# A change to a kernel

A Trainium2 kernel in Tile. Each change is traced through the code before it is run; then its result is given, and at the end why.

## The inputs

The reference program's inputs, by name, type and shape:

~~~text
x: float32 [4, 1024, 256]
ctx_1024: float32 [4, 77, 256]
mask_BxS2_ik1: int32 [4, 77]
g_xattn: float32 [2]
g_ffn: float32 [2]
L0_ffn_gate_w: float32 [8, 256]
L0_ffn_gate_b: float32 [8]
L0_ffn_w1: float32 [8, 256, 256]
L0_ffn_b1: float32 [8, 256]
L0_ffn_w3: float32 [8, 256, 256]
L0_ffn_b3: float32 [8, 256]
L0_ffn_w2: float32 [8, 256, 256]
L0_ffn_b2: float32 [8, 256]
L0_ffn_ws1: float32 [512, 256]
L0_ffn_bs1: float32 [512]
L0_ffn_ws3: float32 [512, 256]
L0_ffn_bs3: float32 [512]
L0_ffn_ws2: float32 [256, 512]
L0_ffn_bs2: float32 [256]
L1_xattn_Wq: float32 [256, 16]
L1_xattn_bq: float32 [16]
L1_xattn_Wk: float32 [256, 16]
L1_xattn_bk: float32 [16]
L1_xattn_Wv: float32 [256, 16]
L1_xattn_bv: float32 [16]
L1_xattn_Wo: float32 [256, 256]
L1_xattn_bo: float32 [256]
L1_ffn_w_gate: int32 [768, 256]
L1_ffn_w_up: int32 [768, 256]
L1_ffn_w_down: int32 [256, 768]
~~~

## The kernel

This version passes the check below. Parts that the changes do not touch are left out, as marked.

~~~python
from collections import deque
from contextlib import ExitStack, nullcontext
import concourse.bass as bass
import concourse.tile as tile
from concourse import mybir
from concourse._compat import with_exitstack
from concourse.masks import make_identity
F32 = mybir.dt.float32
F32R = mybir.dt.float32r
I32 = mybir.dt.int32
U32 = mybir.dt.uint32
AF = mybir.ActivationFunctionType
ALU = mybir.AluOpType
AX = mybir.AxisListType
PSUM = bass.MemoryType.PSUM
P = 128
B, S, D = 4, 1024, 256
SK = 77
DC = D // P
NT = S // P
BLK = 512
TB = BLK // P
NB = S // BLK
E = 8
SH = 2
EI = 256
IC = EI // P
FG = 3
DH = 16
HEADS = D // DH
TS = 256
TT = TS // P
NTILES = (2 * B * S + E * (TS - 1)) // TS
CAPR = B * S + TS
W = D + 2 * E
FAR = 16384.0
ROWS = E * CAPR + E * TS
NEG = -1.0e10
BIG = 3.0e38
UPPER_HALF = 0xFFFFF000
@with_exitstack
def kernel_body(
    ctx: ExitStack,
    tc: tile.TileContext,
    x: bass.AP,
    context: bass.AP,
    mask: bass.AP,
    g_xattn: bass.AP,
# ... lines 49 to 75 left out
):
    nc = tc.nc
    const = ctx.enter_context(tc.tile_pool(name="const", bufs=1))
    xp = ctx.enter_context(tc.tile_pool(name="x", bufs=1))
    wp = ctx.enter_context(tc.tile_pool(name="weights", bufs=1))
    big = ctx.enter_context(tc.tile_pool(name="big", bufs=6))
    xnp = ctx.enter_context(tc.tile_pool(name="xn", bufs=3))
    work = ctx.enter_context(tc.tile_pool(name="work", bufs=7))
    small = ctx.enter_context(tc.tile_pool(name="small", bufs=2))
    ps_up = ctx.enter_context(tc.tile_pool(name="ps_up", bufs=4, space=PSUM))
    ps_dn = ctx.enter_context(tc.tile_pool(name="ps_dn", bufs=2, space=PSUM))
    ps_tp = ctx.enter_context(tc.tile_pool(name="ps_tp", bufs=2, space=PSUM))
    ident = const.tile([P, P], F32, name="ident")
    make_identity(nc, ident)
    xs = [xp.tile([P, NT, D], F32, tag=f"x{b}", name=f"x{b}") for b in range(B)]
    x_v = x.rearrange("b (p t) d -> b p t d", p=P)
    out_v = out.rearrange("b (p t) d -> b p t d", p=P)
    cv = const.tile([SK, B, D], F32, name="cv")
    mask_i = const.tile([SK, B], I32, name="mask_i")
    tg_in = const.tile([P, 4], F32, name="tg_in")
    gw = const.tile([P, DC, E], F32, name="gw")
    gb = const.tile([E, 1], F32, name="gb")
    nc.sync.dma_start(xs[0][:, : NT // 2], x_v[0][:, : NT // 2])
    nc.scalar.dma_start(cv, context.rearrange("b k d -> k b d"))
    nc.sync.dma_start(xs[0][:, NT // 2 :], x_v[0][:, NT // 2 :])
    nc.scalar.dma_start(mask_i, mask.rearrange("b k -> k b"))
    nc.scalar.dma_start(tg_in[:, 0:2], g_xattn.partition_broadcast(P))
# ... lines 103 to 105 left out
    for b in range(1, B):
        nc.sync.dma_start(xs[b], x_v[b])
    b13 = const.tile([P, 2, E, IC], F32, name="b13")
    bs13 = const.tile([P, 2, SH, IC], F32, name="bs13")
    for i, (r, sh) in enumerate(((b1, bs1), (b3, bs3))):
        nc.scalar.dma_start(bs13[:, i], sh)
        nc.scalar.dma_start(b13[:, i], r)
    b2_sb = const.tile([E + 1, D], F32, name="b2_sb")
    nc.scalar.dma_start(b2_sb[:E], b2)
    nc.scalar.dma_start(b2_sb[E : E + 1], bs2)
    ws1_sb, ws3_sb, ws2_sb = [], [], []
    for g in range(SH):
        for sb, src, n in zip((ws1_sb, ws3_sb, ws2_sb), (ws1, ws3, ws2), ("ws1", "ws3", "ws2")):
            t = wp.tile([P, 2, EI], F32, tag=f"{n}_{g}", name=f"{n}_{g}")
            nc.sync.dma_start(t, src[:, g])
            sb.append(t)
    wq_sb = const.tile([P, DC, DH], F32, name="wq_sb")
    wk_sb = const.tile([P, DC, DH], F32, name="wk_sb")
    wv_sb = const.tile([P, DC, DH], F32, name="wv_sb")
    bqkv = const.tile([DH, 3], F32, name="bqkv")
    for i, (t, w, bias) in enumerate(((wq_sb, wq, bq), (wk_sb, wk, bk), (wv_sb, wv, bv))):
        nc.sync.dma_start(t, w)
        nc.sync.dma_start(bqkv[:, i : i + 1], bias)
    wo_sb = work.tile([P, DC, D], F32, tag="t2k", name="wo_sb")
    nc.sync.dma_start(wo_sb, wo)
    bo_sb = const.tile([1, D], F32, name="bo_sb")
    nc.sync.dma_start(bo_sb, bo)
    mhalf = const.tile([P, TB], F32, name="mhalf")
    nc.vector.memset(mhalf, -0.5)
    order = const.tile([P, 1, E], F32, name="order")
    for e in range(E):
        nc.vector.memset(order[:, :, e : e + 1], float(E - e))
    upper = const.tile([P, P], F32, name="upper")
    nc.gpsimd.memset(upper, 1.0)
    nc.gpsimd.affine_select(
        out=upper, in_=upper, pattern=[[1, P]], compare_op=ALU.is_gt, fill=0.0, base=0,
        channel_multiplier=-1,
    )
    ones_sq = const.tile([P, P], F32, name="ones_sq")
    nc.vector.memset(ones_sq, 1.0)
    carry = const.tile([P, 1, E], F32, name="carry0")
    for e in range(E):
        nc.vector.memset(carry[:, :, e : e + 1], float(e * (CAPR // P)))
    steps = const.tile([P, 1, B * S // TS], F32, name="steps")
    nc.gpsimd.iota(
        steps, pattern=[[0, 1], [TS, B * S // TS]], base=0, channel_multiplier=0,
        allow_small_or_imprecise_dtypes=True,
    )
    numbers = const.tile([P, NTILES, 1], F32, name="numbers")
    nc.gpsimd.iota(
        numbers, pattern=[[1, NTILES], [0, 1]], base=0, channel_multiplier=0,
        allow_small_or_imprecise_dtypes=True,
    )
    zero_row = const.tile([P, 1, W], F32, name="zero_row")
    nc.vector.memset(zero_row, 0.0)
    zero = zero_row.to_broadcast([P, TT, W])
    token = const.tile([P, B, NT, 1], F32, name="token")
    nc.gpsimd.iota(
        token, pattern=[[S, B], [1, NT], [0, 1]], base=-int(FAR), channel_multiplier=NT,
        allow_small_or_imprecise_dtypes=True,
# ... lines 166 to 168 left out
    def disjoint(key, ins):
        tc.declare_no_dep(ins.ins, group=key, reason="rows of their own")
        tc.add_to_no_dep_group(key, ins.ins)
    def zero_rest():
        for i in range(E):
            rows = slice(E * CAPR + i * TS, E * CAPR + (i + 1) * TS)
            disjoint("xg", nc.sync.dma_start(
                xg[rows].rearrange("(p tt) d -> p tt d", tt=TT), zero
            ))
    tg = const.tile([P, 4], F32, name="tg")
    nc.scalar.activation(tg, tg_in, AF.Tanh)
    tg_x0, tg_x1, tg_f0, tg_f1 = (tg[:, i : i + 1] for i in range(4))
    m01 = const.tile([SK, B], F32, name="m01")
    nc.vector.tensor_scalar(m01, mask_i, 0.0, None, ALU.not_equal)
    neg = const.tile([SK, B], F32, name="neg")
    nc.vector.tensor_scalar(neg, m01, 1.0, -NEG, ALU.subtract, ALU.mult)
    cT = const.tile([P, DC, B * SK], F32, name="cT")
    def context_T():
        for dc in range(DC):
            pt = ps_tp.tile([P, BLK], F32, tag="tp", name=f"pt_c{dc}")
            for b in range(B):
                nc.tensor.transpose(
                    pt[:, b * SK : (b + 1) * SK],
                    cv[:, b, dc * P : (dc + 1) * P],
                    ident[:SK, :SK],
                )
            nc.vector.tensor_copy(cT[:, dc], pt[:, : B * SK])
    dense, aside = deque(), deque()
    spare = [0.0]
    def fill(us):
        spare[0] += us
        while dense and spare[0] >= dense[0][0] / 2:
            cost, work_item = dense.popleft()
            spare[0] -= cost
            work_item()
        if not dense:
            spare[0] = 0.0
    def slot(us, n=2):
        fill(us)
        for _ in range(min(n, len(aside))):
            aside.popleft()()
    def drain():
        while dense:
            dense.popleft()[1]()
        spare[0] = 0.0
    rows, later = {}, {}
    def stats(b, blk, name):
        mv = small.tile([P, TB, 2], F32, tag="mv", name=f"mv_{name}{b}_{blk}", bufs=6)
        for tt in range(TB):
            st = small.tile([P, 6], F32, tag="st", name=f"st_{name}{b}_{blk}_{tt}", bufs=4)
            nc.vector.bn_stats(st, xs[b][:, blk * TB + tt])
            nc.vector.bn_aggr(mv[:, tt], st)
        ve = small.tile([P, TB], F32, tag="ve", name=f"ve_{name}{b}_{blk}")
        nc.gpsimd.tensor_scalar(ve, mv[:, :, 1], 1e-5, None, ALU.add)
        rs = small.tile([P, TB], F32, tag="rs", name=f"rs_{name}{b}_{blk}", bufs=6)
        nc.gpsimd.tensor_tensor(rs, ve, mhalf, ALU.pow)
        nb = small.tile([P, TB], F32, tag="nb", name=f"nb_{name}{b}_{blk}", bufs=6)
        nc.gpsimd.tensor_tensor(nb, mv[:, :, 0], rs, ALU.mult)
        nc.gpsimd.tensor_scalar(nb, nb, -1.0, None, ALU.mult)
        return rs, nb
    def normalized(b, blk, name, rs, nb):
        if name == "b" and blk == 0:
            rows[b] = xnp.tile([P, NT, W], F32, tag="rows", name=f"rows{b}", bufs=2)
        if name in "cd" and blk == 0:
            later[name, b] = xnp.tile([P, NT, W], F32, tag="rows", name=f"xn_{name}{b}", bufs=2)
        xns = []
        for tt in range(TB):
            if name == "b":
                xn = rows[b][:, blk * TB + tt, :D]
            elif name in "cd":
                xn = later[name, b][:, blk * TB + tt, :D]
            else:
                xn = xnp.tile([P, D], F32, tag="xn", name=f"xn_{name}{b}_{blk}_{tt}", bufs=6)
            nc.scalar.activation(
                xn, xs[b][:, blk * TB + tt], AF.Identity,
                bias=nb[:, tt : tt + 1], scale=rs[:, tt : tt + 1],
            )
            xns.append(xn)
        return xns
    def turned(xns, name):
        pts = [ps_tp.tile([P, BLK], F32, tag="tp", name=f"pt_{name}_{dc}") for dc in range(DC)]
        for tt in range(TB):
            for dc in range(DC):
                nc.tensor.transpose(
                    pts[dc][:, tt * P : (tt + 1) * P], xns[tt][:, dc * P : (dc + 1) * P], ident
                )
        return pts
    def transposed(b, name):
        t = big.tile([P, NB, DC, BLK], F32, tag="big", name=f"xnT_{name}{b}")
        return [t[:, blk] for blk in range(NB)]
    blocks = [(b, blk) for b in range(B) for blk in range(NB)]
    xnTs, xns_a, xns_b, xns_c, xns_d = {}, {}, {}, {}, {}
    xnT_a, score, prob, probT, ln = {}, {}, {}, {}, {}
    xns = {"a": xns_a, "b": xns_b, "c": xns_c, "d": xns_d}
    def ln1(name, n):
        ln[name, n] = stats(*blocks[n], name)
    def ln2(name, n):
        xns[name][n] = normalized(*blocks[n], name, *ln.pop((name, n)))
    def a2(n):
        b, blk = blocks[n]
        if blk == 0:
            xnT_a[b] = transposed(b, "a")
        pts = turned(xns_a.pop(n), f"a{n}")
        nc.scalar.copy(xnT_a[b][blk][:, 0], pts[0])
        nc.vector.tensor_copy(xnT_a[b][blk][:, 1], pts[1])
    def a3(n):
        b, blk = blocks[n]
        scT = ps_up.tile([P, BLK], F32, tag="up", name=f"scT{n}")
        for dc in range(DC):
            nc.tensor.matmul(
                scT[:SK],
                lhsT=cT[:, dc, b * SK : (b + 1) * SK],
                rhs=xnT_a[b][blk][:, dc],
                start=(dc == 0),
                stop=(dc == DC - 1),
            )
        score[n] = work.tile([SK, BLK], F32, tag="t2k", name=f"scs{n}")
        nc.scalar.activation(
            score[n], scT[:SK], AF.Identity, bias=neg[:, b : b + 1], scale=m01[:, b : b + 1]
        )
    def a4(n):
        scs = score.pop(n)
        sc = ps_tp.tile([P, BLK], F32, tag="tp", name=f"sc{n}")
        for tt in range(TB):
            nc.tensor.transpose(
                sc[:, tt * SK : (tt + 1) * SK], scs[:, tt * P : (tt + 1) * P], ident[:SK, :SK]
            )
        nmx = small.tile([P, TB], F32, tag="nmx", name=f"nmx{n}")
        nc.vector.tensor_reduce(
            nmx,
            sc[:, : TB * SK].rearrange("p (t k) -> p t k", k=SK),
            AX.X,
            ALU.max,
            negate=True,
        )
        pr = work.tile([P, TB, SK], F32, tag="pr", name=f"pr{n}", bufs=2)
        sm = small.tile([P, TB], F32, tag="sm", name=f"sm{n}", bufs=4)
        for tt in range(TB):
            nc.scalar.activation(
                pr[:, tt],
                sc[:, tt * SK : (tt + 1) * SK],
                AF.Exp,
                bias=nmx[:, tt : tt + 1],
                accum_out=sm[:, tt : tt + 1],
            )
        prob[n] = pr, sm
    def a5(n):
        pr, sm = prob.pop(n)
        pt = ps_tp.tile([P, BLK], F32, tag="tp", name=f"pt_p{n}")
        for tt in range(TB):
            nc.tensor.transpose(pt[:SK, tt * P : (tt + 1) * P], pr[:, tt], ident)
        prT = work.tile([SK, BLK], F32, tag="gT", name=f"prT{n}", bufs=3)
        nc.vector.tensor_copy(prT, pt[:SK])
        probT[n] = prT, sm
    def a6(n):
        b, blk = blocks[n]
        prT, sm = probT.pop(n)
        rr = small.tile([P, TB], F32, tag="rr", name=f"rr{n}", bufs=2)
        nc.vector.reciprocal(rr, sm)
        nc.vector.tensor_scalar(rr, rr, tg_x0, None, ALU.mult)
        for t in range(blk * TB, (blk + 1) * TB, 2):
            o = ps_dn.tile([P, 2, D], F32, tag="dn", name=f"pv{n}_{t}")
            for j in range(2):
                tt = t + j - blk * TB
                nc.tensor.matmul(
                    o[:, j], lhsT=prT[:, tt * P : (tt + 1) * P], rhs=cv[:, b],
                    start=True, stop=True,
                )
            for j in range(2):
                tt = t + j - blk * TB
                nc.vector.scalar_tensor_tensor(
                    xs[b][:, t + j], o[:, j], rr[:, tt : tt + 1], xs[b][:, t + j],
                    ALU.mult, ALU.add,
                )
    gates = []
    logits = {}
    def b2_(n):
        b, blk = blocks[n]
        if blk == 0:
            xnTs[b] = transposed(b, "b")
        pts = turned(xns_b[n], f"b{n}")
        nc.scalar.copy(xnTs[b][blk][:, 0], pts[0])
        nc.vector.tensor_copy(xnTs[b][blk][:, 1], pts[1])
    def b3_(n):
        b, blk = blocks[n]
        plT = ps_up.tile([P, BLK], F32, tag="up", name=f"plT{n}")
        for dc in range(DC):
            nc.tensor.matmul(
                plT[:E], lhsT=gw[:, dc], rhs=xnTs[b][blk][:, dc],
                start=(dc == 0), stop=(dc == DC - 1),
            )
        lgT = work.tile([E, BLK], F32, tag="gT", name=f"lgT{n}", bufs=3)
        nc.scalar.activation(lgT, plT[:E], AF.Identity, bias=gb)
        logits[n] = lgT
    def b4_(n):
        b, blk = blocks[n]
        lgT = logits.pop(n)
        pl = ps_dn.tile([P, TB, E], F32, tag="dn", name=f"pl{n}")
        for tt in range(TB):
            nc.tensor.transpose(pl[:, tt], lgT[:, tt * P : (tt + 1) * P], ident[:E, :E])
        if blk == 0:
            logits[b, "lg"] = small.tile([P, NT, E], F32, tag="r_lg", name=f"r_lg{b}")
        nc.vector.tensor_copy(logits[b, "lg"][:, blk * TB : (blk + 1) * TB], pl)
    ranked, weighed = {}, {}
    def routing(b):
        nonlocal carry
        def new(n, shape=(P, NT, E)):
            return small.tile(list(shape), F32, tag=f"r_{n}", name=f"r_{n}{b}", bufs=1)
        def wide(a):
            return a.to_broadcast([P, NT, E])
        lg = logits.pop((b, "lg"))
        hot = small.tile([P, 2, NT, E], F32, tag="hot", name=f"hot{b}")
# ... lines 381 to 406 left out
        carry = const.tile([P, 1, E], F32, name=f"carry{b + 1}")
# ... lines 408 to 412 left out
    def weights(b):
        acc, s2, hot = ranked[b]
        ex = weighed.pop(b)
        def wide(a):
            return a.to_broadcast([P, NT, E])
        def new(n, shape=(P, NT, E)):
            return small.tile(list(shape), F32, tag=f"r_{n}", name=f"r_{n}{b}", bufs=1)
# ... lines 420 to 424 left out
        g = const.tile([P, NT, E + 1], F32, name=f"gate{b}")
# ... lines 426 to 432 left out
    def ranks(b):
        acc, s2, hot = ranked.pop(b)
        rank = ps_dn.tile([P, D], F32, tag="dn", name=f"rank{b}")
        flat = "p t e -> p (t e)"
        nc.tensor.matmul(
            rank[:, : NT * E], lhsT=upper, rhs=acc[:, 4:].rearrange(flat), start=True, stop=False
        )
        nc.tensor.matmul(
            rank[:, : NT * E], lhsT=ones_sq, rhs=s2.rearrange(flat), start=False, stop=True
        )
        at = small.tile([P, 2, NT, E], F32, tag="r_at", name=f"r_at{b}", bufs=1)
        for k in range(2):
            nc.vector.tensor_mul(
                at[:, k], hot[:, k], rank[:, : NT * E].rearrange("p (t e) -> p t e", e=E)
            )
        place_f = small.tile([P, 2, NT, 1], F32, tag="place_f", name=f"place_f{b}")
        nc.vector.tensor_reduce(place_f, at, AX.X, ALU.add)
        place = small.tile([P, 2, NT, 1], I32, tag="place", name=f"place{b}")
        nc.vector.tensor_copy(place, place_f)
        def scatter(t, k):
            disjoint("xg", nc.gpsimd.indirect_dma_start(
                out=xg,
                out_offset=bass.IndirectOffsetOnAxis(ap=place[:, k, t], axis=0),
                in_=rows[b][:, t],
                in_offset=None,
            ))
        for t in range(NT):
            for k in range(2):
                aside.append(lambda t=t, k=k: scatter(t, k))
    tiles = {}
    def tile_table():
        pc = ps_dn.tile([P, D], F32, tag="dn", name="ends")
        nc.tensor.matmul(pc[:, :E], lhsT=ones_sq, rhs=carry[:, 0], start=True, stop=True)
        ends_i = const.tile([P, E], I32, name="ends_i")
        nc.vector.tensor_copy(ends_i, pc[:, :E])
        cnt = const.tile([P, E, 1], F32, name="cnt")
# ... lines 469 to 472 left out
        more = small.tile([P, E, B * S // TS], F32, tag="tbl", name="more", bufs=2)
# ... lines 474 to 476 left out
        need = const.tile([P, E, 1], F32, name="need")
        nc.vector.tensor_reduce(need, more, AX.X, ALU.add)
        end = const.tile([P, 1, E], F32, name="end")
# ... lines 480 to 484 left out
        past = small.tile([P, NTILES, E], F32, tag="tbl", name="past", bufs=2)
# ... lines 486 to 488 left out
        ej = const.tile([P, NTILES, 1], F32, name="ej")
        nc.vector.tensor_reduce(ej, past, AX.X, ALU.add)
        of = small.tile([P, NTILES, E], F32, tag="tbl", name="of", bufs=2)
        nc.vector.tensor_mul(of, past, need.rearrange("p e o -> p o e").to_broadcast(wide))
        tb = const.tile([P, NTILES, 1], F32, name="tb")
        nc.vector.tensor_reduce(tb, of, AX.X, ALU.add)
        row = const.tile([P, NTILES, 1], F32, name="row")
# ... lines 496 to 498 left out
        table = const.tile([P, NTILES, 2], I32, name="table")
        nc.vector.tensor_copy(table[:, :, 0:1], row)
        nc.vector.tensor_scalar(table[:, :, 1:2], ej, float(E - 1), None, ALU.min)
        tiles.update(table=table)
# ... lines 503 to 510 left out
        own4 = const.tile([P, NTILES, 1, E], F32, name="own")
        own = own4[:, :, 0]
        last = const.tile([P, 1, E], F32, name="last")
        nc.vector.tensor_scalar(last, order, -1.0, float(E), ALU.mult, ALU.add)
        nc.vector.tensor_tensor(own, last.to_broadcast(wide), ej.to_broadcast(wide), ALU.is_equal)
        bt = const.tile([P, 2, IC, NTILES, 1], F32, name="bt")
        for i in range(2):
            for ic in range(IC):
                of = small.tile([P, NTILES, E], F32, tag="tbl", name=f"of{i}_{ic}", bufs=2)
# ... lines 520 to 524 left out
        tiles.update(bt=bt, own=own4)
    begun = []
    def tile_load(j):
        with tc.issue_after(begun[-2].ins) if len(begun) > 1 else nullcontext():
            return tile_load_now(j)
    def tile_load_now(j):
        table = tiles["table"]
        row = nc.sync.value_load(table[0:1, j, 0:1], min_val=0, max_val=ROWS - TS)
        t = big.tile([P, TT * W + 6 * EI], F32, tag="big", name=f"rows_and_weights{j}")
        xr = t[:, : TT * W].rearrange("p (tt d) -> p tt d", tt=TT)
        w = t[:, TT * W :].rearrange("p (i c n) -> p i c n", i=3, n=EI)
        nc.sync.dma_start(xr, xg[bass.ds(row, TS)].rearrange("(p tt) d -> p tt d", tt=TT))
        e = nc.sync.value_load(table[0:1, j, 1:2], min_val=0, max_val=E - 1)
        for i, src in enumerate((w1, w3, w2)):
            ins = nc.sync.dma_start(w[:, i : i + 1], src[:, bass.ds(e, 1)])
        begun.append(ins)
        return xr, [w[:, i] for i in range(3)]
    def tile_places(j, xr):
        each = small.tile([P, TT, 2, E], F32, tag="each", name=f"each{j}", bufs=3)
        nc.vector.tensor_mul(
            each,
            xr[:, :, D:].rearrange("p tt (w e) -> p tt w e", w=2),
            tiles["own"][:, j : j + 1].to_broadcast([P, TT, 2, E]),
        )
        at = small.tile([P, TT, 2], F32, tag="rowat", name=f"rowat{j}", bufs=4)
        nc.vector.tensor_reduce(at, each, AX.X, ALU.add)
        place = small.tile([P, TT], I32, tag="rowplace", name=f"rowplace{j}", bufs=4)
        nc.vector.tensor_scalar(place, at[:, :, 1], FAR, None, ALU.add)
        return at, place
    def tile_transposed(j, xr):
        pt = ps_tp.tile([P, DC, TS], F32, tag="tp", name=f"pt_r{j}")
        for dc in range(DC):
            for tt in range(TT):
                nc.tensor.transpose(
                    pt[:, dc, tt * P : (tt + 1) * P], xr[:, tt, dc * P : (dc + 1) * P], ident
                )
        xrT = work.tile([P, DC, TS], F32, tag="t2k", name=f"xrT{j}")
        nc.vector.tensor_copy(xrT, pt)
        return xrT
    def tile_up(j, xrT, w):
        bt = tiles["bt"]
        ps = []
        for n, wa in (("pa", w[0]), ("pc", w[1])):
            o = ps_up.tile([P, IC, TS], F32, tag="up", name=f"{n}_r{j}")
# ... lines 569 to 578 left out
        hr = work.tile([P, IC, TS], F32, tag="t2k", name=f"hr{j}")
        for ic in range(IC):
            s = work.tile([P, TS], F32, tag="sr", bufs=3, name=f"sr{j}_{ic}")
# ... lines 582 to 586 left out
    def tile_down(j, hr, w, at, place):
        o = ps_dn.tile([P, TT, D], F32, tag="dn", name=f"y_r{j}")
        for tt in range(TT):
# ... lines 590 to 597 left out
        y = work.tile([P, TT, D], F32, tag="t2k", name=f"yr{j}")
        for tt in range(TT):
            nc.scalar.activation(y[:, tt], o[:, tt], AF.Identity, scale=at[:, tt, 0:1])
        for tt in range(TT):
            disjoint("yg", nc.gpsimd.indirect_dma_start(
                out=yg,
                out_offset=bass.IndirectOffsetOnAxis(ap=place[:, tt : tt + 1], axis=0),
                in_=y[:, tt],
                in_offset=None,
                bounds_check=2 * B * S - 1,
                oob_is_err=False,
            ))
    def routed():
        ahead = 4
        loaded = [tile_load(j) for j in range(ahead)]
        xrT = tile_transposed(0, loaded[0][0])
        behind = None
        for j in range(NTILES):
            if j + ahead < NTILES:
                loaded.append(tile_load(j + ahead))
            xr, w = loaded[j]
            if j + 1 < NTILES:
                nxt = tile_transposed(j + 1, loaded[j + 1][0])
            at = tile_places(j, xr)
            hr = tile_up(j, xrT, w)
            xrT = nxt
            if behind is not None:
                tile_down(*behind)
            behind = (j, hr, w, *at)
        tile_down(*behind)
    def combine(b):
        for k in range(2):
            place = slice((k * B + b) * S, (k * B + b + 1) * S)
            for blk in range(NB):
                ts = slice(blk * TB, (blk + 1) * TB)
                nc.gpsimd.dma_start(
                    xs[b][:, ts],
                    yg[place].rearrange("(p t) d -> p t d", p=P)[:, ts],
                    accum_op=ALU.add,
                )
    hTs = {}
    def shared_up(n):
        b, blk = blocks[n]
        hTs[n] = []
        for g in range(SH):
            for ic in range(IC):
                ps = {}
                def first(g=g, ic=ic, ps=ps):
                    if ic == 0:
                        hTs[n].append(
                            work.tile([P, IC, BLK], F32, tag="hT", name=f"hT{n}_{g}", bufs=6)
                        )
                    ps["a"] = product("pa_s", ws1_sb[g], g, ic)
                def second(g=g, ic=ic, ps=ps):
                    pc = product("pc_s", ws3_sb[g], g, ic)
                    s = work.tile([P, BLK], F32, tag="t2k", name=f"s_s{n}_{g}_{ic}")
                    nc.scalar.activation(s, ps["a"], AF.Silu, bias=bs13[:, 0, g, ic : ic + 1])
                    nc.vector.scalar_tensor_tensor(
                        hTs[n][g][:, ic], pc, bs13[:, 1, g, ic : ic + 1], s, ALU.add, ALU.mult
                    )
                def product(name, w, g, ic):
                    o = ps_up.tile([P, BLK], F32, tag="up", name=f"{name}{n}_{g}_{ic}")
                    for dc in range(DC):
                        nc.tensor.matmul(
                            o,
                            lhsT=w[:, dc, ic * P : (ic + 1) * P],
                            rhs=xnTs[b][blk][:, dc],
                            start=(dc == 0),
                            stop=(dc == DC - 1),
                        )
                    return o
                dense.append((1.72, first))
                dense.append((1.72, second))
    def shared_down(n):
        b, blk = blocks[n]
        gTs = []
        def turn_gates():
            pt = ps_tp.tile([P, BLK], F32, tag="tp", name=f"pt_g{n}")
            for tt in range(TB):
                nc.tensor.transpose(
                    pt[: E + 1, tt * P : (tt + 1) * P], gates[b][:, blk * TB + tt], ident
                )
            gT = work.tile([E + 1, BLK], F32, tag="gT", name=f"gT{n}", bufs=3)
            nc.vector.tensor_copy(gT, pt[: E + 1])
            gTs.append(gT)
        def down(h):
            o = ps_dn.tile([P, 2, D], F32, tag="dn", name=f"y_s{n}_{h}")
            for j in range(2):
                cols = slice((2 * h + j) * P, (2 * h + j + 1) * P)
                nc.tensor.matmul(o[:, j], lhsT=gTs[0][:, cols], rhs=b2_sb, start=True, stop=False)
                for i in range(SH * IC):
                    nc.tensor.matmul(
                        o[:, j],
                        lhsT=hTs[n][i // IC][:, i % IC, cols],
                        rhs=ws2_sb[i // IC][:, i % IC],
                        start=False,
                        stop=(i == SH * IC - 1),
                    )
            t = blk * TB + 2 * h
            nc.vector.scalar_tensor_tensor(
                xs[b][:, t : t + 2], o, tg_f0, xs[b][:, t : t + 2], ALU.mult, ALU.add
            )
        dense.append((0.5, turn_gates))
        for h in range(TB // 2):
            dense.append((4.3, lambda h=h: down(h)))
    vT = const.tile([DH, B * SK], F32, name="vT")
    keys = const.tile([P, DC, B * SK], F32, name="keys")
    key_bias = const.tile([SK, B], F32, name="key_bias")
    wos = const.tile([DH, D], F32, name="wos")
    pT = const.tile([SK + 1, S], F32, name="pT")
    vw = [const.tile([SK + 1, D], F32, name=f"vw{i}") for i in range(2)]
    isd = 1.0 / float(DH) ** 0.5
    def attention1_setup():
        kT = work.tile([P, BLK], F32, tag="t2k", name="kT")
        for i, (w, to) in enumerate(((wk_sb, kT[:DH, : B * SK]), (wv_sb, vT))):
            o = ps_up.tile([P, BLK], F32, tag="up", name=f"pkv{i}")
            for dc in range(DC):
                nc.tensor.matmul(
                    o[:DH, : B * SK], lhsT=w[:, dc], rhs=cT[:, dc],
                    start=(dc == 0), stop=(dc == DC - 1),
                )
            nc.vector.tensor_scalar(
                to, o[:DH, : B * SK], bqkv[:, i + 1 : i + 2], None, ALU.add
            )
        o = ps_tp.tile([P, BLK], F32, tag="tp", name="pt_wq")
        for dc in range(DC):
            nc.tensor.transpose(o[:DH, dc * P : (dc + 1) * P], wq_sb[:, dc], ident)
        wqT = work.tile([P, BLK], F32, tag="t2k", name="wqT")
        nc.vector.tensor_copy(wqT[:DH, :D], o[:DH, :D])
        for dc in range(DC):
            o = ps_up.tile([P, BLK], F32, tag="up", name=f"pkeys{dc}")
            nc.tensor.matmul(
                o[:, : B * SK], lhsT=wqT[:DH, dc * P : (dc + 1) * P], rhs=kT[:DH, : B * SK],
                start=True, stop=True,
            )
            nc.vector.tensor_scalar(keys[:, dc], o[:, : B * SK], isd, None, ALU.mult)
        o = ps_dn.tile([P, D], F32, tag="dn", name="pkb")
        for b in range(B):
            nc.tensor.matmul(
                o[:SK, b : b + 1], lhsT=kT[:DH, b * SK : (b + 1) * SK], rhs=bqkv[:, 0:1],
                start=True, stop=True,
            )
        nc.vector.tensor_scalar(key_bias, o[:SK, :B], isd, None, ALU.mult)
        pick = const.tile([P, DH], F32, name="pick")
        nc.vector.tensor_reduce(pick, ident.rearrange("p (h d) -> p d h", d=DH), AX.X, ALU.add)
        o = ps_dn.tile([P, D], F32, tag="dn", name="pwos")
        for dc in range(DC):
            nc.tensor.matmul(
                o[:DH], lhsT=pick, rhs=wo_sb[:, dc], start=(dc == 0), stop=(dc == DC - 1)
            )
        nc.vector.tensor_copy(wos, o[:DH])
        bo_tg = work.tile([P, BLK], F32, tag="t2k", name="bo_tg")
        nc.vector.tensor_scalar(bo_tg[:1, :D], bo_sb, tg_x1[0:1], None, ALU.mult)
        nc.vector.memset(pT[SK // 32 * 32 :], 1.0)
        for v in vw:
            nc.sync.dma_start(v[SK:], bo_tg[:1, :D])
    xnT_c, mxs, vws, halved = {}, {}, {}, {}
    def c2(n):
        b, blk = blocks[n]
        if blk == 0:
            xnT_c[n], xnT_c[n + 1] = transposed(b, "c")
        pts = turned(xns_c.pop(n), f"c{n}")
        nc.scalar.copy(xnT_c[n][:, 0], pts[0])
        nc.vector.tensor_copy(xnT_c[n][:, 1], pts[1])
    def c4(n):
        b, blk = blocks[n]
        xnT = xnT_c.pop(n)
        if blk == 0:
            mxs[b] = small.tile([SK, NB], F32, tag="mx2", name=f"mx2_{b}")
        sc = ps_up.tile([P, BLK], F32, tag="up", name=f"sq{n}")
        for dc in range(DC):
            nc.tensor.matmul(
                sc[:SK], lhsT=keys[:, dc, b * SK : (b + 1) * SK], rhs=xnT[:, dc],
                start=(dc == 0), stop=(dc == DC - 1),
            )
        half = pT[:SK, blk * BLK : (blk + 1) * BLK]
        nc.scalar.activation(half, sc[:SK], AF.Identity, bias=key_bias[:, b : b + 1])
        nc.vector.reduce_max(mxs[b][:, blk : blk + 1], half, axis=AX.X)
    def c5(b):
        nmx = small.tile([SK, 1], F32, tag="nmx2", name=f"nmx2_{b}")
        nc.vector.tensor_reduce(nmx, mxs.pop(b), AX.X, ALU.max, negate=True)
        sm2 = small.tile([SK, NB], F32, tag="sm2", name=f"sm2_{b}")
        for blk in range(NB):
            half = pT[:SK, blk * BLK : (blk + 1) * BLK]
            nc.scalar.activation(
                half, half, AF.Exp, bias=nmx, accum_out=sm2[:, blk : blk + 1]
            )
        rs2 = small.tile([SK, 1], F32, tag="rs2", name=f"rs2_{b}")
        nc.vector.reduce_sum(rs2, sm2, axis=AX.X)
        nc.vector.reciprocal(rs2, rs2)
        nc.vector.tensor_mul(rs2, rs2, tg_x1[:SK])
        vws[b] = rs2
    def c6(b):
        pv = ps_up.tile([P, D], F32, tag="up", name=f"pvw{b}")
        nc.tensor.matmul(
            pv[:SK], lhsT=vT[:, b * SK : (b + 1) * SK], rhs=wos, start=True, stop=True
        )
        nc.vector.tensor_scalar(vw[b % 2][:SK], pv[:SK], vws[b], None, ALU.mult)
    def c7(b, t):
        o = ps_tp.tile([P, 2, D], F32, tag="tp", name=f"pc{b}_{t}")
        for j in range(2):
            nc.tensor.matmul(
                o[:, j], lhsT=pT[:, (t + j) * P : (t + j + 1) * P], rhs=vw[b % 2],
                start=True, stop=True,
            )
        nc.vector.tensor_add(xs[b][:, t : t + 2], o, xs[b][:, t : t + 2])
    wg_sb, wu_sb, wd_sb = {}, {}, {}
    SCALE = 1.0 / 127.0
    tg_f1s = const.tile([P, 1], F32, name="tg_f1s")
    def dequantize(g):
        for sb, src, place in (
            (wg_sb, wg_int, "ws1"), (wu_sb, wu_int, "ws3"), (wd_sb, wd_int, "ws2")
        ):
            i = work.tile([P, 2, EI], I32, tag="t2k", name=f"{place}_int{g}")
            nc.sync.dma_start(i, src[:, g])
            sb[g] = wp.tile([P, 2, EI], F32R, tag=f"{place}_{g}", name=f"{place}_last{g}")
            nc.vector.tensor_copy(sb[g], i)
    def halves(value, cut, upper, rest):
        nc.vector.tensor_scalar(
            cut.bitcast(U32), value.bitcast(U32), UPPER_HALF, None, ALU.bitwise_and
        )
        nc.scalar.copy(upper, cut)
        nc.gpsimd.tensor_tensor(rest, value, cut, ALU.subtract)
    def d2(n):
        pts = turned(xns_d.pop(n), f"d{n}")
        xp = big.tile([P, DC, 2, BLK], F32R, tag="big", name=f"xp{n}")
        for dc in range(DC):
            x4 = work.tile([P, BLK], F32, tag="t2k", name=f"x4_{n}_{dc}")
            nc.scalar.copy(x4, pts[dc])
            xm = work.tile([P, BLK], F32, tag="t2k", name=f"xm{n}_{dc}")
            halves(x4, xm, xp[:, dc, 0], xp[:, dc, 1])
        halved[n] = xp
    GO = (2, 0, 1)
    late, casts = deque(), []
    def last_layer(n):
        b, blk = blocks[n]
        ys = []
        def up(i):
            g, cols = GO[i // IC], slice(i % IC * P, (i % IC + 1) * P)
            pa = ps_up.tile([P, BLK], F32, tag="up", name=f"pa_f{n}_{i}")
            pc = ps_up.tile([P, BLK], F32, tag="up", name=f"pc_f{n}_{i}")
            for o, w in ((pa, wg_sb[g]), (pc, wu_sb[g])):
                for dc in range(DC):
                    for part in range(2):
                        nc.tensor.matmul(
                            o, lhsT=w[:, dc, cols], rhs=halved[n][:, dc, part],
                            start=(dc == 0 and part == 0), stop=(dc == DC - 1 and part == 1),
                        )
            s = work.tile([P, BLK], F32, tag="t2k", name=f"s_f{n}_{i}")
            nc.scalar.activation(s, pa, AF.Silu, scale=SCALE)
            h = work.tile([P, BLK], F32, tag="t2k", name=f"h_f{n}_{i}")
            nc.vector.scalar_tensor_tensor(h, pc, SCALE, s, ALU.mult, ALU.mult)
            hm = work.tile([P, BLK], F32, tag="t2k", name=f"hm_f{n}_{i}")
            hh = work.tile([P, 2, BLK], F32R, tag="hT", name=f"hh{n}_{i}", bufs=6)
            nc.vector.tensor_scalar(
                hm.bitcast(U32), h.bitcast(U32), UPPER_HALF, None, ALU.bitwise_and
            )
            nc.gpsimd.tensor_tensor(hh[:, 1], h, hm, ALU.subtract)
            if casts:
                casts.pop()()
            casts.append(lambda: nc.scalar.copy(hh[:, 0], hm))
            halved[n, i] = hh
        def down(i):
            if i == 0:
                for dc in range(DC):
                    ys.append(ps_dn.tile([P, BLK], F32, tag="dn", name=f"yT_f{n}_{dc}"))
            hh = halved.pop((n, i))
            if i == FG * IC - 1 and casts and n == len(blocks) - 1:
                casts.pop()()
            for dc, y in enumerate(ys):
                for part in range(2):
                    nc.tensor.matmul(
                        y,
                        lhsT=wd_sb[GO[i // IC]][:, i % IC, dc * P : (dc + 1) * P],
                        rhs=hh[:, part],
                        start=(i == 0 and part == 0),
                        stop=(i == FG * IC - 1 and part == 1),
                    )
            if i == FG * IC - 1:
                for dc in range(DC):
                    t = work.tile([P, BLK], F32, tag="t2k", name=f"yT{n}_{dc}")
                    nc.scalar.activation(t, ys[dc], AF.Identity, scale=tg_f1s)
                    ys[dc] = t
        def back(half):
            pt = ps_tp.tile([P, 2, D], F32, tag="tp", name=f"pt_y{n}_{half}")
            for j in range(2):
                tt = 2 * half + j
                for dc in range(DC):
                    nc.tensor.transpose(
                        pt[:, j, dc * P : (dc + 1) * P], ys[dc][:, tt * P : (tt + 1) * P], ident
                    )
            ts = slice(blk * TB + 2 * half, blk * TB + 2 * half + 2)
            nc.vector.tensor_add(xs[b][:, ts], pt, xs[b][:, ts])
            if half == 1:
                ts = slice(blk * TB, (blk + 1) * TB)
                nc.sync.dma_start(out_v[b][:, ts], xs[b][:, ts])
        n_ic, behind = FG * IC, 2
        for i in range(n_ic):
            dense.append((1.9, lambda i=i: up(i)))
            for _ in range(min(len(late), 1 if i < behind else 2)):
                dense.append(late.popleft())
            if i >= behind:
                dense.append((0.95, lambda i=i: down(i - behind)))
        for i in range(n_ic - behind, n_ic):
            late.append((0.95, lambda i=i: down(i)))
        late.append((0.6, lambda: back(0)))
        late.append((0.6, lambda: back(1)))
    def first_attention():
        us = 1.75
        for n in (0, 1):
            ln1("a", n)
        ln2("a", 0)
        context_T()
        a2(0)
        ln2("a", 1)
        a3(0)
        ln1("a", 2)
        a2(1)
        a3(1)
        a4(0)
        ln2("a", 2)
        a4(1)
        a5(0)
        a2(2)
        a6(0)
        ln1("b", 0)
        a5(1)
        a3(2)
        a6(1)
        ln1("b", 1)
        a4(2)
        ln2("b", 0)
        ln1("a", 3)
        a5(2)
        a6(2)
        ln1("b", 2)
        ln2("a", 3)
        zero_rest()
        rounds = [(3, 0), (4, 1), (5, 2), (6, 3), (7, 4, 5), (None, 6), (None, 7)]
        for r, (n, *ms) in enumerate(rounds):
            a = n is not None
            more = rounds[r + 1] if r + 1 < len(rounds) else ()
            if a:
                a2(n)
                slot(us)
                a3(n)
                slot(us)
            for i, m in enumerate(ms):
                b2_(m)
                shared_up(m)
                slot(us)
                if a and i == 0:
                    a4(n)
                slot(us)
                b3_(m)
                slot(us)
                if a and i == 0:
                    a5(n)
                b4_(m)
                slot(us)
                if m % NB == NB - 1:
                    routing(m // NB)
                    slot(us)
            if a:
                a6(n)
                ln1("b", n)
                slot(us)
            for m in ms:
                if m % NB == NB - 1:
                    b = m // NB
                    weights(b)
                    slot(us)
                    ranks(b)
                    slot(us)
                    for blk in range(NB):
                        shared_down(b * NB + blk)
            for m in more[1:]:
                ln2("b", m)
            if a and n + 1 < len(blocks):
                ln1("a", n + 1)
                slot(us)
                ln2("a", n + 1)
            slot(us)
    def second_attention(b):
        us = 2.9
        n0 = b * NB
        if b + 1 < B:
            combine(b + 1)
        for step in (c2, c4):
            for n in (n0, n0 + 1):
                step(n)
                slot(us)
        c5(b)
        slot(us)
        if b + 1 < B:
            ln1("c", n0 + 2)
        c6(b)
        slot(us)
        if b + 1 < B:
            ln1("c", n0 + 3)
        slot(us / 2)
        for t in range(0, NT, 2):
            c7(b, t)
            if t == NT // 2 - 2:
                ln1("d", n0)
            slot(us / 2)
        ln1("d", n0 + 1)
        ln2("d", n0)
        slot(us)
        d2(n0)
        slot(us)
        ln2("d", n0 + 1)
        slot(us)
        d2(n0 + 1)
        if b + 1 < B:
            ln2("c", n0 + 2)
            ln2("c", n0 + 3)
    engines = {mybir.EngineType.PE, mybir.EngineType.Activation, mybir.EngineType.DVE}
    with tc.manual_schedule(engines=engines):
        first_attention()
        tile_table()
        attention1_setup()
        slot(12.0)
        routed()
        combine(0)
        dequantize(GO[0])
        nc.vector.tensor_scalar(tg_f1s, tg_f1, SCALE, None, ALU.mult)
        slot(20.0)
        for n in range(NB):
            ln1("c", n)
            slot(3.0)
        for n in range(NB):
            ln2("c", n)
        for b in range(B):
            second_attention(b)
            if b == 0:
                drain()
                for g in GO[1:]:
                    dequantize(g)
            for blk in range(NB):
                last_layer(b * NB + blk)
        dense.extend(late)
        drain()
def _in_major(w, groups):
    n = w.shape[0] // groups
    return w.reshape(groups, n, 2, 128).transpose(3, 0, 2, 1)
def _hidden_major(w, groups):
    return w.reshape(w.shape[0], groups, 2, 128).transpose(3, 1, 2, 0)
def _per_hidden(v, groups):
    return v.reshape(groups, 2, 128).transpose(2, 0, 1)
def kernel(**inputs):
# ... lines 1049 to 1055 left out
    laid = {
        "x": i["x"],
        "context": i["ctx_1024"],
        "mask": i["mask_BxS2_ik1"],
        "g_xattn": i["g_xattn"],
# ... lines 1061 to 1089 left out
    for name, a in laid.items():
        a = _np.ascontiguousarray(a)
        arrays[f"in_{name}_dram"] = a
        args.append(
            nc.dram_tensor(
# ... lines 1095 to 1097 left out
    args.append(
        nc.dram_tensor("out_0_dram", i["x"].shape, F32, kind="ExternalOutput").ap()
# ... lines 1100 to 1105 left out
~~~

## The check

Each version is built for the chip and then run in the instruction-level simulator with its race detector on. The run must end, and the outputs must be finite and agree with the reference within bounds. A version can fail by a data race, a semaphore race, a deadlock, NaN or inf, wrong values, a read of memory that it has not written, or a refusal by the build. The simulator fills memory that was never written with NaN and refuses most reads of bytes that still belong to an earlier tile. Tile gives a tile its slot at its first write; tiles of one tag take their slots in the order in which the code first writes them, while other ready work may be reordered; a deadlock over slots is found when the kernel is built.

## Change 1, to the kernel above

~~~diff
--- before.py
+++ after.py
@@ -90,13 +90,13 @@
     xs = [xp.tile([P, NT, D], F32, tag=f"x{b}", name=f"x{b}") for b in range(B)]
     x_v = x.rearrange("b (p t) d -> b p t d", p=P)
     out_v = out.rearrange("b (p t) d -> b p t d", p=P)
-    cv = const.tile([SK, B, D], F32, name="cv")
+    cv = work.tile([SK, B, D], F32, tag="cv", name="cv", bufs=1)
     mask_i = const.tile([SK, B], I32, name="mask_i")
     tg_in = const.tile([P, 4], F32, name="tg_in")
     gw = const.tile([P, DC, E], F32, name="gw")
     gb = const.tile([E, 1], F32, name="gb")
     nc.sync.dma_start(xs[0][:, : NT // 2], x_v[0][:, : NT // 2])
-    nc.scalar.dma_start(cv, context.rearrange("b k d -> k b d"))
+    nc.sync.dma_start(cv, context.rearrange("b k d -> k b d"))
     nc.sync.dma_start(xs[0][:, NT // 2 :], x_v[0][:, NT // 2 :])
     nc.scalar.dma_start(mask_i, mask.rearrange("b k -> k b"))
     nc.scalar.dma_start(tg_in[:, 0:2], g_xattn.partition_broadcast(P))
@@ -110,9 +110,11 @@
     for i, (r, sh) in enumerate(((b1, bs1), (b3, bs3))):
         nc.scalar.dma_start(bs13[:, i], sh)
         nc.scalar.dma_start(b13[:, i], r)
-    b2_sb = const.tile([E + 1, D], F32, name="b2_sb")
+    b2_sb = const.tile([P, D], F32, name="b2_sb")
     nc.scalar.dma_start(b2_sb[:E], b2)
     nc.scalar.dma_start(b2_sb[E : E + 1], bs2)
+    for b in range(1, B):
+        nc.gpsimd.tensor_copy(b2_sb[32 * b : 32 * b + E + 1], b2_sb[: E + 1])
     ws1_sb, ws3_sb, ws2_sb = [], [], []
     for g in range(SH):
         for sb, src, n in zip((ws1_sb, ws3_sb, ws2_sb), (ws1, ws3, ws2), ("ws1", "ws3", "ws2")):
@@ -238,7 +240,7 @@
             elif name in "cd":
                 xn = later[name, b][:, blk * TB + tt, :D]
             else:
-                xn = xnp.tile([P, D], F32, tag="xn", name=f"xn_{name}{b}_{blk}_{tt}", bufs=6)
+                xn = xnp.tile([P, D], F32, tag="xn", name=f"xn_{name}{b}_{blk}_{tt}", bufs=8)
             nc.scalar.activation(
                 xn, xs[b][:, blk * TB + tt], AF.Identity,
                 bias=nb[:, tt : tt + 1], scale=rs[:, tt : tt + 1],
@@ -645,7 +647,7 @@
                 def first(g=g, ic=ic, ps=ps):
                     if ic == 0:
                         hTs[n].append(
-                            work.tile([P, IC, BLK], F32, tag="hT", name=f"hT{n}_{g}", bufs=6)
+                            work.tile([P, IC, BLK], F32, tag="hT", name=f"hT{n}_{g}", bufs=5)
                         )
                     ps["a"] = product("pa_s", ws1_sb[g], g, ic)
                 def second(g=g, ic=ic, ps=ps):
@@ -668,23 +670,28 @@
                     return o
                 dense.append((1.72, first))
                 dense.append((1.72, second))
-    def shared_down(n):
-        b, blk = blocks[n]
-        gTs = []
-        def turn_gates():
-            pt = ps_tp.tile([P, BLK], F32, tag="tp", name=f"pt_g{n}")
+    gT = const.tile([P, S], F32, name="gT")
+    def turn_gates(b):
+        for blk in range(NB):
+            pt = ps_tp.tile([P, BLK], F32, tag="tp", name=f"pt_g{b}_{blk}")
             for tt in range(TB):
                 nc.tensor.transpose(
                     pt[: E + 1, tt * P : (tt + 1) * P], gates[b][:, blk * TB + tt], ident
                 )
-            gT = work.tile([E + 1, BLK], F32, tag="gT", name=f"gT{n}", bufs=3)
-            nc.vector.tensor_copy(gT, pt[: E + 1])
-            gTs.append(gT)
+            nc.vector.tensor_copy(
+                gT[32 * b : 32 * b + E + 1, blk * BLK : (blk + 1) * BLK], pt[: E + 1]
+            )
+    def shared_down(n):
+        b, blk = blocks[n]
         def down(h):
             o = ps_dn.tile([P, 2, D], F32, tag="dn", name=f"y_s{n}_{h}")
             for j in range(2):
                 cols = slice((2 * h + j) * P, (2 * h + j + 1) * P)
-                nc.tensor.matmul(o[:, j], lhsT=gTs[0][:, cols], rhs=b2_sb, start=True, stop=False)
+                here = slice(blk * BLK + (2 * h + j) * P, blk * BLK + (2 * h + j + 1) * P)
+                own = slice(32 * b, 32 * b + E + 1)
+                nc.tensor.matmul(
+                    o[:, j], lhsT=gT[own, here], rhs=b2_sb[own], start=True, stop=False
+                )
                 for i in range(SH * IC):
                     nc.tensor.matmul(
                         o[:, j],
@@ -697,14 +704,13 @@
             nc.vector.scalar_tensor_tensor(
                 xs[b][:, t : t + 2], o, tg_f0, xs[b][:, t : t + 2], ALU.mult, ALU.add
             )
-        dense.append((0.5, turn_gates))
         for h in range(TB // 2):
             dense.append((4.3, lambda h=h: down(h)))
     vT = const.tile([DH, B * SK], F32, name="vT")
     keys = const.tile([P, DC, B * SK], F32, name="keys")
     key_bias = const.tile([SK, B], F32, name="key_bias")
     wos = const.tile([DH, D], F32, name="wos")
-    pT = const.tile([SK + 1, S], F32, name="pT")
+    second = {}
     vw = [const.tile([SK + 1, D], F32, name=f"vw{i}") for i in range(2)]
     isd = 1.0 / float(DH) ** 0.5
     def attention1_setup():
@@ -748,6 +754,7 @@
         nc.vector.tensor_copy(wos, o[:DH])
         bo_tg = work.tile([P, BLK], F32, tag="t2k", name="bo_tg")
         nc.vector.tensor_scalar(bo_tg[:1, :D], bo_sb, tg_x1[0:1], None, ALU.mult)
+        second["pT"] = pT = work.tile([SK + 1, S], F32, tag="cv", name="pT", bufs=1)
         nc.vector.memset(pT[SK // 32 * 32 :], 1.0)
         for v in vw:
             nc.sync.dma_start(v[SK:], bo_tg[:1, :D])
@@ -770,7 +777,7 @@
                 sc[:SK], lhsT=keys[:, dc, b * SK : (b + 1) * SK], rhs=xnT[:, dc],
                 start=(dc == 0), stop=(dc == DC - 1),
             )
-        half = pT[:SK, blk * BLK : (blk + 1) * BLK]
+        half = second["pT"][:SK, blk * BLK : (blk + 1) * BLK]
         nc.scalar.activation(half, sc[:SK], AF.Identity, bias=key_bias[:, b : b + 1])
         nc.vector.reduce_max(mxs[b][:, blk : blk + 1], half, axis=AX.X)
     def c5(b):
@@ -778,7 +785,7 @@
         nc.vector.tensor_reduce(nmx, mxs.pop(b), AX.X, ALU.max, negate=True)
         sm2 = small.tile([SK, NB], F32, tag="sm2", name=f"sm2_{b}")
         for blk in range(NB):
-            half = pT[:SK, blk * BLK : (blk + 1) * BLK]
+            half = second["pT"][:SK, blk * BLK : (blk + 1) * BLK]
             nc.scalar.activation(
                 half, half, AF.Exp, bias=nmx, accum_out=sm2[:, blk : blk + 1]
             )
@@ -797,7 +804,7 @@
         o = ps_tp.tile([P, 2, D], F32, tag="tp", name=f"pc{b}_{t}")
         for j in range(2):
             nc.tensor.matmul(
-                o[:, j], lhsT=pT[:, (t + j) * P : (t + j + 1) * P], rhs=vw[b % 2],
+                o[:, j], lhsT=second["pT"][:, (t + j) * P : (t + j + 1) * P], rhs=vw[b % 2],
                 start=True, stop=True,
             )
         nc.vector.tensor_add(xs[b][:, t : t + 2], o, xs[b][:, t : t + 2])
@@ -810,7 +817,10 @@
         ):
             i = work.tile([P, 2, EI], I32, tag="t2k", name=f"{place}_int{g}")
             nc.sync.dma_start(i, src[:, g])
-            sb[g] = wp.tile([P, 2, EI], F32R, tag=f"{place}_{g}", name=f"{place}_last{g}")
+            if g < SH:
+                sb[g] = wp.tile([P, 2, EI], F32R, tag=f"{place}_{g}", name=f"{place}_last{g}")
+            else:
+                sb[g] = work.tile([P, 2, EI], F32R, tag="gT", name=f"{place}_last{g}", bufs=3)
             nc.vector.tensor_copy(sb[g], i)
     def halves(value, cut, upper, rest):
         nc.vector.tensor_scalar(
@@ -848,7 +858,7 @@
             h = work.tile([P, BLK], F32, tag="t2k", name=f"h_f{n}_{i}")
             nc.vector.scalar_tensor_tensor(h, pc, SCALE, s, ALU.mult, ALU.mult)
             hm = work.tile([P, BLK], F32, tag="t2k", name=f"hm_f{n}_{i}")
-            hh = work.tile([P, 2, BLK], F32R, tag="hT", name=f"hh{n}_{i}", bufs=6)
+            hh = work.tile([P, 2, BLK], F32R, tag="hT", name=f"hh{n}_{i}", bufs=5)
             nc.vector.tensor_scalar(
                 hm.bitcast(U32), h.bitcast(U32), UPPER_HALF, None, ALU.bitwise_and
             )
@@ -903,15 +913,15 @@
         late.append((0.6, lambda: back(0)))
         late.append((0.6, lambda: back(1)))
     def first_attention():
-        us = 1.75
+        us = 1.1
         for n in (0, 1):
             ln1("a", n)
         ln2("a", 0)
+        a2(0)
         context_T()
-        a2(0)
         ln2("a", 1)
+        ln1("a", 2)
         a3(0)
-        ln1("a", 2)
         a2(1)
         a3(1)
         a4(0)
@@ -919,6 +929,7 @@
         a4(1)
         a5(0)
         a2(2)
+        ln1("a", 3)
         a6(0)
         ln1("b", 0)
         a5(1)
@@ -926,12 +937,12 @@
         a6(1)
         ln1("b", 1)
         a4(2)
+        ln2("a", 3)
         ln2("b", 0)
-        ln1("a", 3)
         a5(2)
         a6(2)
         ln1("b", 2)
-        ln2("a", 3)
+        ln1("a", 4)
         zero_rest()
         rounds = [(3, 0), (4, 1), (5, 2), (6, 3), (7, 4, 5), (None, 6), (None, 7)]
         for r, (n, *ms) in enumerate(rounds):
@@ -953,6 +964,8 @@
                 slot(us)
                 if a and i == 0:
                     a5(n)
+                    if n + 1 < len(blocks):
+                        ln2("a", n + 1)
                 b4_(m)
                 slot(us)
                 if m % NB == NB - 1:
@@ -969,33 +982,35 @@
                     slot(us)
                     ranks(b)
                     slot(us)
+                    turn_gates(b)
+                    slot(us)
                     for blk in range(NB):
                         shared_down(b * NB + blk)
             for m in more[1:]:
                 ln2("b", m)
-            if a and n + 1 < len(blocks):
-                ln1("a", n + 1)
-                slot(us)
-                ln2("a", n + 1)
+            if a and n + 2 < len(blocks):
+                ln1("a", n + 2)
             slot(us)
     def second_attention(b):
         us = 2.9
         n0 = b * NB
+        c2(n0)
+        slot(us)
+        c2(n0 + 1)
+        slot(us)
         if b + 1 < B:
-            combine(b + 1)
-        for step in (c2, c4):
-            for n in (n0, n0 + 1):
-                step(n)
-                slot(us)
+            ln1("c", n0 + 2)
+        c4(n0)
+        slot(us)
+        c4(n0 + 1)
+        slot(us)
         c5(b)
         slot(us)
         if b + 1 < B:
-            ln1("c", n0 + 2)
+            ln1("c", n0 + 3)
+        slot(us)
         c6(b)
         slot(us)
-        if b + 1 < B:
-            ln1("c", n0 + 3)
-        slot(us / 2)
         for t in range(0, NT, 2):
             c7(b, t)
             if t == NT // 2 - 2:
@@ -1005,21 +1020,24 @@
         ln2("d", n0)
         slot(us)
         d2(n0)
+        if b + 1 < B:
+            ln2("c", n0 + 2)
+        ln2("d", n0 + 1)
         slot(us)
-        ln2("d", n0 + 1)
         slot(us)
         d2(n0 + 1)
         if b + 1 < B:
-            ln2("c", n0 + 2)
             ln2("c", n0 + 3)
+        slot(us)
     engines = {mybir.EngineType.PE, mybir.EngineType.Activation, mybir.EngineType.DVE}
     with tc.manual_schedule(engines=engines):
         first_attention()
         tile_table()
         attention1_setup()
-        slot(12.0)
+        slot(20.0)
         routed()
         combine(0)
+        combine(1)
         dequantize(GO[0])
         nc.vector.tensor_scalar(tg_f1s, tg_f1, SCALE, None, ALU.mult)
         slot(20.0)
@@ -1032,6 +1050,8 @@
             second_attention(b)
             if b == 0:
                 drain()
+                combine(2)
+                combine(3)
                 for g in GO[1:]:
                     dequantize(g)
             for blk in range(NB):
~~~

### Trace

1. The diff, in order.
   - `cv` moves from `const` to `work` tag "cv", bufs=1, and its load moves to the sync queue.
   - `b2_sb` becomes [P, D], and three GpSimd copies replicate rows 0..8 at 32, 64 and 96.
   - Tag "xn" goes from 6 to 8 bufs. Tag "hT" goes from 6 to 5, for both `hT` and `hh`.
   - `gT` becomes a const [P, S]. `turn_gates(b)` writes rows 32b..32b+8, and the bias matmul reads `gT[own, here]` and `b2_sb[own]`.
   - `pT` takes tag "cv" inside `attention1_setup` and is reached through `second["pT"]`.
   - Group 2 of the dequantized weights moves to tag "gT" (bufs=3).
   - `first_attention` and `second_attention` are reordered. `us` is 1.1, one slot becomes 20.0, and the `combine` calls move.

2. Space per partition. "xn" adds 2 x 1 KiB, "hT" drops 4 KiB, and const `gT` adds 4 KiB. `pT` shares with `cv`, which drops 4 KiB, and three `wp` tiles of 2 KiB go. `b2_sb` is unchanged at 1 KiB. The net is a shrinkage of 8 KiB.

3. Does `pT` overwrite a live `cv`? Readers of `cv` are `context_T` and `a6`. The last `a6(7)` is in round (7, 4, 5), before `attention1_setup` allocates `pT`. Both tiles are 4096 bytes per partition. The single slot passes at the memset, which follows all the readers in code order, so no wait points backwards. Bytes of `pT`: the memset fills rows 64..77, `c4` fills rows 0..76 of both halves, and row 77 stays one. `c7` reads all 78 rows after that. The inner `def second` is local to `shared_up`, so the dict keeps its name elsewhere.

4. Bias operands. For b=0 the rows are 0..8, for b=2 64..72, for b=3 96..104. Both operands start at the same partition, and the Trainium skill's TensorE page allows row tiles at 0/32/64/96. `gT` rows are written by the DVE copy from `pt[: E + 1]`, a PSUM read with a quadrant-aligned SBUF write. The `b2_sb` rows come from GpSimd copies of the two DMA'd pieces, and Tile sees those writes. Each copy reads only rows 0..8, so none reads what another Pool copy wrote. Unwritten rows such as 9..31 are outside `own`.

5. Could the bias matmul at row group b collide with its neighbours in the same bank? Its neighbours are K=128 matmuls that occupy all four row groups, so a tile in one of those groups conflicts with them and cannot run beside them. The j=0 group is complete before j=1's `start=True` clears the bank's bits, so no partial sum is lost.

6. Is `gates[b]` there for `turn_gates(b)`? The call follows `weights(b)` and `ranks(b)`; the append itself is in left-out lines. `shared_down` is queued after it, so `gT` precedes its readers.

7. "hT" with 5 slots. Dense order is up0, up1, down0, down1, up2, and so on. Four tiles are live before down0, the fifth is hT2_0, and hT2_1 reuses a slot freed by down0, already emitted. For `hh`: two are left from the previous block, up0 makes three, the late down(4) makes two, up1 three, and up2 again three. The maximum of three fits five.

8. "gT" slots. `prT` and `lgT` have at most two live in a round. After `first_attention` nothing else uses the tag, and `dequantize(2)` takes exactly three tiles of 2 KiB.

9. Does the smaller `us` leave too much dense work before `routed`? Each shared_up costs 13.76 and each shared_down 8.6, 178.9 in all. Effective slots per round are 6, 12, 8, 12, 16, 5, 9, or 68; at 1.1 that is 74.8, and 108.9 after the slots in `tile_table` (14.1) and `slot(20.0)`. Cumulative marks: down1 ends at 44.7, down3 at 89.4, up4 at 103.2. So `xnTs[2]` and `xnTs[3]` stay in "big" during `routed`, leaving four of six slots. Loads 0..3 fill them. Load i waits for `tile_down(i-4)`, emitted in trip i-3, while load i is first used in trip i-1: load 4 waits on trip 1 and is used in trip 3. No cycle arises. A dangling `pa` leaves three "up" slots, and `tile_up` needs two.

10. Are the sums in `xs` complete before layer "c" statistics? b=0: down0/1 and `combine(0)` precede `ln1("c", 0)`. b=1: down2/3 end at 89.4 and `combine(1)` is issued right after `routed`, before `ln1("c", 2)`. b=2, 3: the `drain()` and `combine(2)`, `combine(3)` precede `second_attention(1)`, where `ln1("c", 4)` is first. `dequantize(0)` and `(1)` also follow the drain, so shared weights are dead.

11. Scatters in `aside`. ranks(0) adds 16; three slots in round 1 and eight in round 2 pop more than 16, before `rows[2]` is written at the end of round 3. ranks(2) has 3 + 5 slots, exactly 16, by the end of round 5. After ranks(3) four slots pop 8 of 16, against three slots and 6 in the passing version. Lines of `tile_table` that may empty the rest are left out; on the printed lines the count only improves.

12. First-attention order. `ln2("a", n+1)` now sits beside `a5(n)`, before the next round's `a2`; a3's is before round 0, a4's in round 0, a7's in round 3. Its `ln1` is a round earlier, with a4 just before the loop. Live `rs`/`nb` tiles reach about four of six. "xn" holds two blocks of four in eight slots. `context_T` still precedes `a3(0)`.

13. Second attention. In tag "rows" (2 slots), `xn_c0` is free after `c2(1)`, `xn_d0` takes one, `xn_c1` the other, and `xn_d1` waits for `d2(1)`, already emitted. "big" in b=0 holds at most `xnTs[2]`, `xnTs[3]`, the c tile and two `xp`: five of six. Later, slots total about 37.7 against two last layers at 36.6, so `xp0` is consumed before `xp4` needs its slot.

14. Weighing. No printed line yields a fault. The riskiest new access is the bias product on rows 96..104, closed by the copies `b2_sb[32 * b : 32 * b + E + 1]` and the matching `gT` write. The remaining doubt lies in slot pressure during `routed` and in the partition-shifted Pool copy. The forecast is a pass.

Verdict before the run: it passes the check (chance of passing: 80 in 100).

### Result

The version passed the check.

## Why change 1 passed

A near version deadlocked:

~~~text
DeadlockException: Deadlock detected!
Tile gT3_1839 (needed by I-1845, InstTensorCopy from kernel.py::680) is waiting for a slot of tag 'gates' of pool 'work' (bufs=2); all of that tag's slots are held by gT1_1337, gT2_1623.
Tile y_s2_1_1904 (needed by I-1905, InstMatmult from kernel.py::688) is waiting for a slot of tag 'dn' of pool 'ps_dn' (bufs=2); all of that tag's slots are held by ends_1876, y_s2_0_1858.
If the tiles on a line above must be live at the same time, raise bufs= for their tag or give some of them another tag.
  line 1117, in kernel: with _tile.TileContext(nc) as tc:
~~~

From that version to this one:

~~~diff
--- before.py
+++ after.py
@@ -111,7 +111,9 @@
         nc.scalar.dma_start(bs13[:, i], sh)
         nc.scalar.dma_start(b13[:, i], r)
-    b2_sb = const.tile([E + 1, D], F32, name="b2_sb")
+    b2_sb = const.tile([P, D], F32, name="b2_sb")
     nc.scalar.dma_start(b2_sb[:E], b2)
     nc.scalar.dma_start(b2_sb[E : E + 1], bs2)
+    for b in range(1, B):
+        nc.gpsimd.tensor_copy(b2_sb[32 * b : 32 * b + E + 1], b2_sb[: E + 1])
     ws1_sb, ws3_sb, ws2_sb = [], [], []
     for g in range(SH):
@@ -669,7 +671,6 @@
                 dense.append((1.72, first))
                 dense.append((1.72, second))
-    gTs = {}
+    gT = const.tile([P, S], F32, name="gT")
     def turn_gates(b):
-        gTs[b] = work.tile([E + 1, S], F32, tag="gates", name=f"gT{b}", bufs=2)
         for blk in range(NB):
             pt = ps_tp.tile([P, BLK], F32, tag="tp", name=f"pt_g{b}_{blk}")
@@ -678,5 +679,7 @@
                     pt[: E + 1, tt * P : (tt + 1) * P], gates[b][:, blk * TB + tt], ident
                 )
-            nc.vector.tensor_copy(gTs[b][:, blk * BLK : (blk + 1) * BLK], pt[: E + 1])
+            nc.vector.tensor_copy(
+                gT[32 * b : 32 * b + E + 1, blk * BLK : (blk + 1) * BLK], pt[: E + 1]
+            )
     def shared_down(n):
         b, blk = blocks[n]
@@ -686,6 +689,7 @@
                 cols = slice((2 * h + j) * P, (2 * h + j + 1) * P)
                 here = slice(blk * BLK + (2 * h + j) * P, blk * BLK + (2 * h + j + 1) * P)
+                own = slice(32 * b, 32 * b + E + 1)
                 nc.tensor.matmul(
-                    o[:, j], lhsT=gTs[b][:, here], rhs=b2_sb, start=True, stop=False
+                    o[:, j], lhsT=gT[own, here], rhs=b2_sb[own], start=True, stop=False
                 )
                 for i in range(SH * IC):
~~~

The easiest place to break is `turn_gates(3)`, written while the downs of blocks 2 and 3 are still queued in `dense`. Recounted: up0 to down1 cost 44.72, up2 and up3 bring 72.24, so the first down of block 2 is emitted at 74.39. When `turn_gates(3)` is written, 66 counting slots of 1.1 have given 72.6; the 68th gives 74.8.

The passing version holds `gT = const.tile([P, S], F32, name="gT")` and writes each batch to `gT[32 * b : 32 * b + E + 1, ...]`. No batch needs a slot released by another's readers.

The near version allocated `tag="gates"`, `bufs=2`. Its message names two waits of the cycle: gT3 needs a slot held by gT1 and gT2. The gT1 slot frees only after the downs of blocks 2 and 3. y_s2_1 lacks a `dn` slot, held by ends and y_s2_0. Their DVE readers are likely queued behind the blocked gT3 copy, since DVE is under `manual_schedule`; the message does not name those readers. The rule comes from the message and the code: where a claimant's first write is on an engine under `manual_schedule`, the slot it needs must not depend on readers that are queued behind it or wait for work queued behind it. `own` on both operands and the `b2_sb` copies keep the rows matched.

The trace in hindsight. Step 9's pace recounts correctly: 68 counting slots, 74.8, then 108.9. It shows the downs running late, but was applied to "big" and "up", never to the gate tiles. Steps 1 and 6 record the const `gT` and its order without saying that it removes a slot wait. So the main risk was closed only in part; the riskiest line named was the row match.

Step 12 is false in "reach about four of six": at most three pairs are pending, such as b4, b5, b6 in round 3.

Steps 6 and 11 rest on left-out lines (`gates`, the last eight scatters). The pass settles slot pressure during `routed` and the doubt over the shifted Pool copy in the simulator; a chip run is not run.

To carry over. Where deferred work reads a rotating tile and the next claimant's first write is on an engine under `manual_schedule`, count the queue's progress at that write: the readers that free its slot must not be queued behind it or wait for work queued behind it.
